# A change to a kernel

A Trainium2 kernel in raw Bass. Each change is traced through the code before it is run; then its result is given, and at the end why.

## The inputs

From the reference program:

~~~python
kernel_name = 'mk_early_fusion_embed_d1_tok_img1024_r4_b71e93'
~~~

The reference program's inputs, by name, type and shape:

~~~text
x: float32 [64, 3, 64, 64]
x_txt: int32 [64, 128]
L0_tok_W: float32 [256, 768]
L0_txt_emb0: float32 [5000, 256]
L0_txt_emb1: float32 [5000, 64]
L0_txt_emb2: float32 [40000, 16]
L0_txt_emb3: float32 [217735, 4]
L0_txt_W0: float32 [256, 256]
L0_txt_W1: float32 [256, 64]
L0_txt_W2: float32 [256, 16]
L0_txt_W3: float32 [256, 4]
L0_attn_W_in: float32 [256, 256]
L0_attn_W_router: float32 [4, 256]
L0_attn_W_kv: float32 [256, 256]
L0_attn_W_beta: float32 [128, 256]
L0_attn_b_beta: float32 [4, 32]
L0_attn_W_q: float32 [32, 256]
L0_attn_W_out: float32 [256, 32]
L0_ffn_gate_w: float32 [8, 256]
L0_ffn_down_w: float32 [8, 64, 256]
L0_ffn_down_b: float32 [8, 64]
L0_ffn_up_w: float32 [8, 256, 64]
L0_ffn_up_b: float32 [8, 256]
~~~

## The kernel

This version passes the check below. Parts that the changes do not touch are left out, as marked.

~~~python
from contextlib import ExitStack
import concourse.bass as bass
from concourse import mybir
P = 128
ALU = mybir.AluOpType
ACT = mybir.ActivationFunctionType
AX = mybir.AxisListType
F32 = mybir.dt.float32
I32 = mybir.dt.int32
U32 = mybir.dt.uint32
ds = bass.ds
EPS_LN = 1e-5
PRIMED = 1
def early_fusion_kernel(nc, patches, wtok, idx, embs, wtxt, w_in, w_proj, b_beta, w_out,
# ... lines 15 to 17 left out
    B, T, D = out.shape
    DK = D // P
    NS = w_out.shape[1 - 1] // 4
    NP = w_proj.shape[2]
    TG = GT // B
    NT = GT // P
    NG = T // TG
    TG_TXT = TXT_TILES // NT
    TILES = NG * NT
    NB = P // NS
    KO, VO, BO, QO = 0, P, 2 * P, 3 * P
    OPW = 3 * P + NS
    LO = OPW
    SLOTS = B // NB
    UA = 2 * NB
    XM = 4
    E = up_b.shape[0]
    C = w_down.shape[3]
    ROWS = [e.shape[0] for e in embs]
    WID = [e.shape[1] for e in embs]
    COL = [sum(WID[:i]) for i in range(5)]
    XW = COL[4]
    LOW = [sum(ROWS[:i]) for i in range(4)]
    XS = 4
    XK = [(0, P), (P, P), (2 * P, XW - 2 * P)]
# ... lines 43 to 49 stand in the diff
    gate_d = nc.dram_tensor("gate_dram", [B, T + 1, P], F32).ap()
    sq_d = nc.dram_tensor("sq_dram", [B, T + 1, P], F32).ap()
    topi = nc.dram_tensor("top_index_dram", [B, 2], U32).ap()
    with ExitStack() as whole:
        def sb(ctx, name, shape, dt=F32):
            return ctx.enter_context(nc.sbuf_tensor(name, shape, dt))
        def sem(name):
            return whole.enter_context(nc.semaphore(name))
        ps = whole.enter_context(nc.psum_tensor("ps", [P, 8, 512], F32))
        EARLY = IG * FK * GT
        held = sb(whole, "held", [P, EARLY + TILES * D])
        early = held[:, 0:EARLY]
        H = held[:, EARLY:EARLY + TILES * D].rearrange("p (k d) -> p k d", d=D)
        sm = sb(whole, "sm", [P, TILES, NB])
        primed = {name: sem(name) for name in (
            "h_ps", "xnT_ps", "xcatT_ready", "p2_ps", "opb_ready", "p1_ps", "xpT_ready", "kss_ready",
            "p2_read_act", "kn_ready", "kqT_read", "tanh_ready", "xt_ps", "xt_read", "sum_ready", "z_ready",
# ... lines 67 to 70 left out
                for s in primed.values():
                    sp.sem_inc(s, PRIMED)
        turns_dve, turns_pool = sem("turns_dve"), sem("turns_pool")
        ident = sb(whole, "ident", [P, P])
        fold = sb(whole, "fold", [P, B])
        eps_t = sb(whole, "eps_t", [P, 1])
        wout_sb, wout_in = sb(whole, "wout_sb", [P, D]), sem("wout_in")
        scan = whole.enter_context(ExitStack())
        consts_sb, consts_in = sb(scan, "consts_sb", [P, 4, P]), sem("consts_in")
        spread_v, spread_b, mask = consts_sb[:, 0, :], [consts_sb[:, 1 + X, :] for X in range(2)], consts_sb[:, 3, :]
        KV = sb(scan, "KV", [P, 2, TG, XM, P])
        KT_COL = 2 * TG * SLOTS
        KT_AT = EARLY - 5 * NB * KT_COL
        KT = early[:, KT_AT:EARLY].rearrange("p (g n v t s) -> p g n v t s", v=2, g=5, n=NB, t=TG)
        def key_columns(v, t, s):
            at = KT_AT + (v * TG + t) * SLOTS + s
# ... lines 87 to 104 stand in the diff
                             ).then_inc(ops_in[v], 16)
            for X in range(2):
                sp.dma_start(KV[32 * X + 48:32 * X + 52, v].rearrange("p t x f -> p t (x f)"),
                             beta_d[:, ds(b * TG, TG), 4 * X:4 * X + 4].rearrange(
                                 "(g a) t s f -> a g t (s f)", a=2)[0]).then_inc(ops_in[v], 16)
        with ExitStack() as ctx:
            patch_sb = early.rearrange("p (g k t) -> p g k t", g=IG, k=FK)
            wtok_sb = sb(ctx, "wtok_sb", [P, FK, D])
            wtxt_sb = sb(ctx, "wtxt_sb", [P, 3, D])
            win_sb = sb(ctx, "win_sb", [P, DK, D])
            wproj_sb = sb(ctx, "wproj_sb", [P, DK, NP])
            bb_sb = sb(ctx, "bb_sb", [P, P])
            idx_sb = sb(ctx, "idx_sb", [P, TXT_TILES], I32)
            idx_f = sb(ctx, "idx_f", [P, TXT_TILES])
            below = sb(ctx, "below", [P, TXT_TILES])
            rel = sb(ctx, "rel", [P, 4, TXT_TILES], I32)
# ... lines 121 to 127 left out
            xn = KV[:, 1, 0:2].rearrange("p t x f -> p (t x f)").rearrange("p (j d) -> p j d", j=NT)
            xnT, sg, xpT = (KV[:, 1, 2 * k:2 * k + 2].rearrange("p k x f -> p k (x f)") for k in (1, 2, 3))
# ... lines 130 to 135 left out
            qT = sb(ctx, "qT", [NS, 2, NB, TG, SLOTS])
# ... lines 137 to 145 left out
            P1_PS = ps[:, 6:6 + DK, :]
            P2_PS = ps[:, 4:4 + NT, :]
            weights_in, idx_in, wtok_in = sem("weights_in"), sem("idx_in"), sem("wtok_in")
            patch_in = [sem(f"patch_in{g}") for g in range(IG)]
            masks_step, masks_ready = sem("masks_step"), sem("masks_ready")
            idx_step, rel_ready = sem("idx_step"), sem("rel_ready")
            patch_h = sem("patch_h")
            xcat_clear, rel_staged = sem("xcat_clear"), sem("rel_staged")
            gathered = [sem(f"gathered{u}") for u in range(XS)]
            xcatT_ps, xcatT_ready = sem("xcatT_ps"), primed["xcatT_ready"]
            h_ps, h_ready = primed["h_ps"], sem("h_ready")
            stats_ready, mv_ready, std_ready, rstd_ready = (sem("stats_ready"), sem("mv_ready"),
                                                            sem("std_ready"), sem("rstd_ready"))
            xn_ready, xnT_ps, xnT_ready = sem("xn_ready"), primed["xnT_ps"], sem("xnT_ready")
            p1_ps, sg_ready, xpT_ready = primed["p1_ps"], sem("sg_ready"), primed["xpT_ready"]
            p2_ps, p2_read_act, kn_ready = primed["p2_ps"], primed["p2_read_act"], primed["kn_ready"]
# ... lines 162 to 168 stand in the diff
            STORES = 16 * 2 * NT
            def store(sp, n, u):
                sp.wait_ge(kn_ready, n + 1 + PRIMED)
                sp.wait_ge(opb_ready, n + 1 + PRIMED)
                for j in range(NT):
                    for tp in range(2):
                        sp.dma_start(kvb_d[:, ds(n * TG + (2 * j + tp), 1)].rearrange("q o s f -> q (o s) f"),
                                     opb[B * tp:B * tp + B, u, j, 0:3 * P]).then_inc(opb_stored[u], 16)
            def store_columns(sp, n, u):
                sp.wait_ge(kqT_read, n + 1 + PRIMED)
                sp.dma_start(keyT_d[:, :, :, ds(n * TG, TG)].rearrange("g n j t s -> (n j) g (t s)"),
# ... lines 180 to 196 stand in the diff
                    sp.dma_start(idx_sb[:], idx).then_inc(idx_in, 16)
                    sp.dma_start(wtok_sb[:], wtok).then_inc(wtok_in, 16)
                    for g in range(IG):
                        sp.dma_start(patch_sb[:, g], patches[g]).then_inc(patch_in[g], 16)
                    for k, (c0, n) in enumerate(XK):
                        sp.dma_start(wtxt_sb[0:n, k, :], wtxt[c0:c0 + n, :]).then_inc(weights_in, 16)
                    sp.dma_start(win_sb[:], w_in).then_inc(weights_in, 16)
                    sp.dma_start(wproj_sb[:], w_proj).then_inc(weights_in, 16)
                    sp.dma_start(bb_sb[:], b_beta).then_inc(weights_in, 16)
# ... lines 206 to 217 stand in the diff
                    nc.gpsimd.memset(fold[:], 0.0).then_inc(masks_step, 1)
                    nc.gpsimd.memset(eps_t[:], EPS_LN).then_inc(masks_ready, 1)
                    pool.wait_ge(masks_step, 2)
                    nc.gpsimd.affine_select(out=ident[:], in_=ident[:], compare_op=ALU.not_equal, fill=1.0,
                                            base=0, pattern=[[-1, P]], channel_multiplier=1).then_inc(masks_ready, 1)
                    nc.gpsimd.affine_select(out=fold[:], in_=fold[:], compare_op=ALU.not_equal, fill=1.0,
                                            base=0, pattern=[[-1, B]], channel_multiplier=1).then_inc(masks_step, 1)
                    pool.wait_ge(masks_step, 3)
                    nc.gpsimd.affine_select(out=fold[:], in_=fold[:], compare_op=ALU.not_equal, fill=1.0,
                                            base=-B, pattern=[[-1, B]], channel_multiplier=1).then_inc(masks_ready, 1)
                    def gather(n, u):
                        pool.wait_ge(xcat_clear, n + 1)
                        pool.wait_ge(rel_staged, n + 1)
                        pool.sem_inc(turns_pool, 1)
                        for j in range(NT):
                            for t in range(4):
# ... lines 234 to 241 left out
                def _(dve):
# ... lines 243 to 246 left out
                    for t in range(4):
# ... lines 248 to 250 left out
                        nc.vector.scalar_tensor_tensor(rel[:, t, :], idx_f[:], float(LOW[t]), below[:],
                                                       ALU.subtract, ALU.add).then_inc(rel_ready, 1)
# ... lines 253 to 259 left out
                    nc.vector.memset(KV[:, 0], 0.0).then_inc(kv_clear, 1)
# ... lines 261 to 291 left out
                    def group(n, u, text, again, last):
# ... lines 293 to 295 left out
                        if not last:
# ... lines 297 to 303 left out
                        if not last:
# ... lines 305 to 309 left out
                        nc.vector.tensor_reduce(
                            kss[:].rearrange("p j n -> p (j n)"),
                            ksq[:].rearrange("p j (n i) -> p (j n) i", n=NB), AX.X, ALU.add).then_inc(kss_ready, 1)
                        dve.wait_ge(p2_read_act, n + 1 + PRIMED)
                        dve.wait_ge(opb_ready, n + PRIMED)
                        nc.vector.tensor_tensor(
                            beta_in[:], P2_PS[:, :, BO:BO + P], bb_sb[:].unsqueeze(1).to_broadcast([P, NT, P]),
                            ALU.add).then_inc(beta_in_ready, 1)
                        nc.vector.tensor_copy(router_lg[:, ds(n * NT, NT), :], P2_PS[:, :, LO:LO + NB])
                        dve.wait_ge(knorm_ready, n + 1)
                        nc.vector.tensor_scalar(knorm[:], knorm[:], 1e-6, None, ALU.add).then_inc(knorm_step, 1)
# ... lines 321 to 323 left out
                        nc.vector.scalar_tensor_tensor(
                            opb[:, u % 2, :, KO:KO + P].rearrange("p j (n i) -> p j n i", n=NB),
                            P2_PS[:, :, KO:KO + P].rearrange("p j (n i) -> p j n i", n=NB), -1.0,
                            knorm[:].unsqueeze(3).to_broadcast([P, NT, NB, NS]), ALU.mult, ALU.mult).then_inc(kn_ready, 1)
# ... lines 328 to 332 left out
                    for n in range(TG_TXT - XS, NG):
                        group(n, n % XS, n < TG_TXT, False, n == NG - 1)
                @block.scalar
                def _(act):
# ... lines 337 to 343 left out
                    def group(n, u, text, last):
# ... lines 345 to 347 left out
                        if not last:
# ... lines 349 to 351 left out
                        nc.scalar.activation(ksq[:], P2_PS[:, :, KO:KO + P], ACT.Square).then_inc(ksq_ready, 1)
                        act.wait_ge(opb_stored[u], (n - u) * (STORES // 2) + PRIMED)
                        nc.scalar.activation(opb[:, u, :, VO:VO + P], P2_PS[:, :, VO:VO + P], ACT.Copy)
                        nc.scalar.activation(opb[:, u, :, QO:QO + NS], P2_PS[:, :, QO:QO + NS],
                                             ACT.Copy).then_inc(p2_read_act, 1)
                        act.wait_ge(kss_ready, n + 1 + PRIMED)
                        act.wait_ge(kn_ready, n + PRIMED)
                        nc.scalar.activation(knorm[:], kss[:], ACT.Sqrt).then_inc(knorm_ready, 1)
                        if not last:
                            turned(n + 1)
                        act.wait_ge(beta_in_ready, n + 1)
                        nc.scalar.activation(opb[:, u, :, BO:BO + P], beta_in[:], ACT.Sigmoid).then_inc(opb_ready, 1)
                        if text:
                            act.wait_ge(h_ps, n + 1 + PRIMED)
                            nc.scalar.activation(H[:, ds((n + IG) * NT, NT), :], H_PS, ACT.Copy).then_inc(h_ready, 1)
                        act.wait_ge(kqT_ps, n + 1)
                        act.wait_ge(kqT_stored[u], (n - u) * 16 + PRIMED)
                        nc.scalar.activation(kT[:, u].rearrange("p g t s -> p t g s"),
                                             ps[:, 4, :].rearrange("p (t g s) -> p t g s", t=TG, g=NB), ACT.Copy)
                        nc.scalar.activation(qT[:, u].rearrange("p g t s -> p t g s"),
                                             ps[0:NS, 5, :].rearrange("p (t g s) -> p t g s", t=TG, g=NB),
                                             ACT.Copy).then_inc(kqT_read, 1)
# ... lines 374 to 383 stand in the diff
                            H[:, g * NT:(g + 1) * NT, :],
                            ps[:, 4 * g:4 * g + 2, :].rearrange("p k (j d) -> p (k j) d", d=D),
                            ACT.Copy).then_inc(h_ready, 1)
                        if g == 0:
                            act.wait_ge(masks_ready, 3)
                            norm_std(0)
                    turned(0)
                    with act.Fori(0, TG_TXT // 2) as i:
                        for u in range(2):
                            group(i * 2 + u, u, True, False)
                    for n in range(TG_TXT, NG):
                        group(n, n % 2, False, n == NG - 1)
                @block.tensor
                def _(pe):
                    pe.wait_ge(wtok_in, 16)
                    for g in range(IG):
# ... lines 400 to 435 left out
                    def group(n, u, text, text_after, last):
# ... lines 437 to 457 left out
                        if not last:
# ... lines 459 to 466 left out
                        for j in range(NT):
                            nc.tensor.transpose(ps[:, 4, j * P:(j + 1) * P], opb[:, u % 2, j, KO:KO + P], ident[:])
                            mm = nc.tensor.transpose(ps[0:NS, 5, j * P:(j + 1) * P], opb[:, u % 2, j, QO:QO + NS],
                                                     ident[:])
                        mm.then_inc(kqT_ps, 1)
                    norm_transpose(0, False)
                    text_start(0, 0)
                    with pe.Fori(0, TG_TXT // XS - 1) as i:
                        for u in range(XS):
                            group(i * XS + u, u, True, True, False)
                    for n in range(TG_TXT - XS, NG):
                        group(n, n % XS, n < TG_TXT, n + 1 < TG_TXT, n == NG - 1)
            router_step, route_ready, route_ps = sem("router_step"), sem("route_ready"), sem("route_ps")
            logits_centred, exp_ready, routeT_ready = sem("logits_centred"), sem("exp_ready"), sem("routeT_ready")
            route_out = sem("route_out")
            CT = TILES // 3
            with nc.Block() as block:
                @block.sync
# ... lines 485 to 499 stand in the diff
                            for tp in range(2):
                                sp.dma_start(
                                    route_d[:, CT * k:CT * k + CT, :, tp, h].rearrange("g k n s -> (k n) g s"),
                                    routeT[0:NB * CT, k, h, B * tp:B * tp + B].rearrange("p (g s) -> p g s", g=NB)
                                ).then_inc(route_out, 16)
                    sp.wait_ge(route_out, 16 * 12)
                @block.gpsimd
                def _(pool):
                    pool.wait_ge(patch_h, IG)
                    nc.gpsimd.memset(KT, 0.0).then_inc(kt_clear, 1)
                    pool.wait_ge(p2_ps, NG + PRIMED)
                    nc.gpsimd.memset(KV[:, 1], 0.0).then_inc(kv_clear, 1)
                @block.scalar
                def _(act):
                    act.wait_ge(logits_centred, 1)
                    nc.scalar.activation(ex[:], ex[:], ACT.Exp).then_inc(exp_ready, 1)
                @block.vector
                def _(dve):
# ... lines 518 to 528 left out
                    for m in range(4):
                        for n in range(m + 1, 4):
                            link(nc.vector.tensor_tensor(cmp[:], router_lg[:, :, m], router_lg[:, :, n], ALU.is_ge))
                            link(nc.vector.tensor_tensor(rank[:, :, n], rank[:, :, n], cmp[:], ALU.add))
                            link(nc.vector.scalar_tensor_tensor(rank[:, :, m], rank[:, :, m], 1.0, cmp[:],
                                                                ALU.add, ALU.subtract))
                    link(nc.vector.tensor_scalar(rank[:], rank[:], 2.0, None, ALU.is_lt))
                    dve.wait_ge(exp_ready, 1)
                    link(nc.vector.tensor_reduce(tot[:], ex[:], AX.X, ALU.add))
# ... lines 538 to 541 left out
                    link(nc.vector.tensor_reduce(tot[:], ex[:], AX.X, ALU.add))
                    link(nc.vector.tensor_scalar(tot[:], tot[:], 1e-8, None, ALU.add))
# ... lines 544 to 546 left out
                    for k in range(3):
                        dve.wait_ge(route_ps, k + 1)
                        nc.vector.tensor_copy(routeT[0:NB * CT, k, 0, :], ps[0:NB * CT, k, 0:P]).then_inc(routeT_ready, 1)
                        nc.vector.tensor_scalar(routeT[0:NB * CT, k, 1, :], ps[0:NB * CT, k, 0:P], -1.0, 1.0,
                                                ALU.mult, ALU.add).then_inc(routeT_ready, 1)
# ... lines 552 to 558 left out
        with scan:
            S = sb(scan, "S", [P, SLOTS * P])
            keep = sb(scan, "keep", [P, SLOTS * P])
            decayed = sb(scan, "decayed", [P, 2, UNIT])
            brep = sb(scan, "brep", [P, 2, 2, 2 * UNIT])
            route = sb(scan, "route", [P, 2, TG // 2, NB, 2, 2, SLOTS])
            delta = sb(scan, "delta", [P, XM, TG, P])
            seen = sb(scan, "seen", [P, NT, P])
            seen_in, seen_step, seen_ready, gate_out = sem("seen_in"), sem("seen_step"), sem("seen_ready"), sem("gate_out")
            state_ready, r_ps, delta_ready, flushed = (sem("state_ready"), sem("r_ps"), sem("delta_ready"),
                                                       [primed[f"sq_out{q}"] for q in range(2)])
            zero16, zero16_ready = sb(scan, "zero16", [P, UNIT], mybir.dt.bfloat16), sem("zero16_ready")
            arg_open = [sem(f"arg_open{a}") for a in range(2)]
            beta_ps, decay_a, seed_b, decayed_ready = sem("beta_ps"), sem("decay_a"), sem("seed_b"), sem("decayed_ready")
            round_ps, arg_ps, tanh_ready = sem("round_ps"), sem("arg_ps"), primed["tanh_ready"]
            scaled_ready, keep_ready = sem("scaled_ready"), sem("keep_ready")
            route_in = [sem(f"route_in{v}") for v in range(2)]
            brep_in = [sem(f"brep_in{q}") for q in range(2)]
# ... lines 577 to 592 stand in the diff
                    def load_route(b, v):
                        for g in range(NB):
                            sp.dma_start(
                                route[NS * g:NS * g + NS, v].rearrange("p k n t h s -> p (k n t h s)"),
                                route_d[ds(g, 1), ds(b * (TG // 2), TG // 2)].rearrange(
                                    "g k n t h s -> g (k n t h s)").to_broadcast([NS, 2 * TG * NB * SLOTS])).then_inc(
                                        route_in[v], 16)
                    def load_brep(k, q):
                        for g in range(NB):
                            sp.dma_start(
                                brep[NS * g:NS * g + NS, q],
                                beta_d[2 * g + 1:2 * g + 2, ds(k * 2, 2)].rearrange("o t s f -> o t (s f)").to_broadcast(
                                    [NS, 2, 2 * UNIT])).then_inc(brep_in[q], 16)
                    def flush(w, q, steps):
                        for c in range(4):
                            sp.dma_start(
                                sq_d[:, ds(w * 4, steps)].rearrange("(g a x k) t f -> a k g x (t f)", a=2, x=XM, k=2)[
# ... lines 610 to 621 left out
                    def store_gate(b):
                        sp.wait_ge(seen_ready, b + 1)
                        for tp in range(2):
                            sp.dma_start(gate_d[:, ds(b * TG, TG), :].rearrange("b (j tp) f -> tp b j f", tp=2)[tp],
                                         seen[B * tp:B * tp + B]).then_inc(gate_out, 16)
                    def batch(b, v, first, last):
                        for p in range(4):
                            if not (last and p >= 2):
                                sp.wait_ge(decayed_ready, b * 16 + (4 * p + 4))
                                load_brep(b * 4 + (p + 2), p % 2)
                            if p % 2:
                                sp.wait_ge(delta_ready, b * 16 + (8 * (p // 2) + 8))
                                flush(b * 2 + p // 2, p // 2, 4)
                            if p == 0 and not first:
                                load_seen(b - 1)
                            if p == 2 and not first:
# ... lines 638 to 651 stand in the diff
                    for q in range(2):
                        load_brep(q, q)
                    sp.wait_ge(kv_clear, 2)
                    for v in range(2):
                        batch(v, v, v == 0, False)
                    with sp.Fori(1, BODIES - 1) as i:
                        for v in range(2):
                            batch(i * 2 + v, v, False, False)
                    batch(T // TG - 2, 0, False, False)
                    batch(T // TG - 1, 1, False, True)
                    load_seen(T // TG - 1)
                    store_gate(T // TG - 1)
                    sp.wait_ge(gate_out, 32 * (T // TG))
                    sp.wait_ge(delta_ready, 2 * T + 2)
                    flush(T // 4, 0, 1)
                    sp.wait_ge(flushed[0], 64 * (T // 8 + 1) + PRIMED)
                    sp.wait_ge(flushed[1], 64 * (T // 8) + PRIMED)
# ... lines 669 to 681 stand in the diff
                        for r in range(BODY):
                            if r % 2 == 0:
                                pool.wait_ge(brep_in[(r // 2) % 2], i * 256 + 64 * (r // 4 + 1))
                            if r % TG == 0:
                                pool.wait_ge(route_in[r // TG], i * 64 + 64)
                            for X in range(2):
                                step(i * BODY + r, r, X)
                    with pool.Fori(0, BODIES) as i:
                        body(i)
                @block.scalar
                def _(act):
                    def step(t, X):
                        act.wait_ge(decayed_ready, t * 2 + (X + 1))
                        act.wait_ge(arg_open[1], t * 2 + (X + 1))
                        nc.scalar.activation(ARG[1][X], decayed[:, X], ACT.Copy).then_inc(seed_b, 1)
                        act.wait_ge(arg_ps, t * 2 + (X + 1))
                        nc.scalar.activation(NEW[1][X], ARG[1][X], ACT.Tanh).then_inc(tanh_ready, 1)
                        act.wait_ge(state_ready, t * 4 + (2 * X + 4))
                        nc.scalar.activation(NEW[0][X], ARG[0][X], ACT.Tanh).then_inc(tanh_ready, 1)
# ... lines 701 to 703 left out
                        act.wait_ge(seen_step, b + 1)
                        nc.scalar.activation(seen[:], seen[:], ACT.Identity, bias=1.0).then_inc(seen_ready, 1)
                    def body(i, first):
                        for r in range(BODY):
                            for X in range(2):
                                step(i * BODY + r, X)
                            if r % TG == TG - 3 and not (first and r < TG):
                                output_gate(i * 2 + (r // TG - 1))
                    body(0, True)
                    with act.Fori(1, BODIES) as i:
                        body(i, False)
                    output_gate(T // TG - 1)
                @block.tensor
                def _(pe):
                    def retrieve(t, r, X):
                        pe.wait_ge(state_ready, t * 4 + (2 * X + 2))
# ... lines 720 to 728 stand in the diff
                        nc.tensor.matmul(R[X], spread_v, KV[:, r // TG, r % TG, 2 * X:2 * X + 2, :].rearrange(
                            "p m f -> p (m f)"), start=True, stop=False)
                    def spread_beta(r, X):
                        nc.tensor.matmul(BETA, spread_b[X], KV[:, r // TG, r % TG].rearrange("p x f -> p (x f)"),
                                         start=True, stop=True).then_inc(beta_ps, 1)
                    def open_arg(a, X):
                        nc.tensor.matmul(ARG[a][X], zero16[:, 0:P], zero16[:], start=True, stop=False).then_inc(
                            arg_open[a], 1)
                    def outer(t, r, X):
                        pe.wait_ge(delta_ready, t * 2 + (X + 1))
                        pe.wait_ge(decay_a, t * 2 + (X + 1))
                        pe.wait_ge(seed_b, t * 2 + (X + 1))
                        for k in range(2):
                            for m in range(2):
                                for a in range(2):
                                    c = 2 * a + k
                                    u = 2 * m + k
                                    mm = nc.tensor.matmul(
                                        ARG[a][X][:, u * P:(u + 1) * P],
                                        KV[32 * c:32 * c + 16, r // TG, r % TG, 2 * X + m, :],
# ... lines 749 to 754 left out
                    def body(i, last):
                        for r in range(BODY):
                            t = i * BODY + r
                            tail = last and r == BODY - 1
                            nxt = (r + 1) % BODY
                            for X in range(2):
# ... lines 761 to 769 left out
                                if X == 0 and nxt % TG == 0 and not tail:
                                    v = nxt // TG
                                    pe.wait_ge(ops_in[v], (i + (1 if v == 0 else 0)) * OPS_PER_BATCH + OPS_PER_BATCH)
# ... lines 773 to 775 left out
                    pe.wait_ge(ops_in[0], OPS_PER_BATCH)
# ... lines 777 to 783 left out
                    pe.wait_ge(ops_in[0], (T // BODY) * OPS_PER_BATCH + 64)
                    for X in range(2):
                        retrieve(T, 0, X)
                @block.vector
                def _(dve):
                    def decay(t, X):
                        dve.wait_ge(state_ready, t * 4 + (2 * X + 2))
                        dve.wait_ge(beta_ps, t * 2 + (X + 1))
                        dve.wait_ge(arg_open[0], t * 2 + (X + 1))
                        nc.vector.tensor_tensor(ARG[0][X], BETA, S[:, at(0, X)], ALU.mult).then_inc(decay_a, 1)
                    def residual(t, r, X):
                        dve.wait_ge(r_ps, t * 2 + (X + 1))
                        nc.vector.tensor_tensor(
                            delta[:, 2 * X:2 * X + 2, r % TG, :], R[X].rearrange("p (m f) -> p m f", m=2),
                            mask.unsqueeze(1).to_broadcast([P, 2, P]), ALU.mult).then_inc(delta_ready, 1)
                    def scaled(t, r, a, X):
# ... lines 800 to 818 stand in the diff
                            if r % TG == 0:
                                dve.wait_ge(route_in[r // TG], i * 64 + 64)
                            half(t, r, 0, (t, 1), False)
                            if (r + 1) % 4 == 0:
                                q = ((r + 1) // 4) % 2
                                dve.wait_ge(flushed[q], i * 128 + (64 * ((r + 1) // 8) + PRIMED))
                            half(t, r, 1, (t + 1, 0), last and r == BODY - 1)
                    for X in range(2):
                        for a in (1, 0):
                            nc.vector.memset(S[:, at(a, X)], 0.0).then_inc(state_ready, 1)
                    nc.vector.memset(zero16[:], 0.0).then_inc(zero16_ready, 1)
                    dve.wait_ge(consts_in, 16)
                    decay(0, 0)
                    residual(0, 0, 0)
                    with dve.Fori(0, BODIES - 1) as i:
                        body(i, False)
                    body(BODIES - 1, True)
                    residual(T, 0, 1)
        after = whole.enter_context(ExitStack())
        spare_sb = early[:, 0:T * NS]
# ... lines 839 to 846 left out
        with ExitStack() as ctx:
            sq, gate, z = (early[:, k * 2 * UNIT:(k + 1) * 2 * UNIT].rearrange("p (u j f) -> p u j f", u=2, j=NT)
                           for k in range(3))
            zT = early[:, 6 * UNIT:7 * UNIT].rearrange("p (j c) -> p j c", j=NT)
            xn = early[:, 7 * UNIT:11 * UNIT].rearrange("p (u j d) -> p u j d", u=2, j=NT)
# ... lines 852 to 865 left out
            def groups(eng, turn):
                for g in range(2):
                    turn(g, g, g == 0, False)
                with eng.Fori(1, NG // 2 - 1) as i:
                    for u in range(2):
                        turn(i * 2 + u, u, False, False)
                for u in range(2):
                    turn(NG - 2 + u, u, False, u == 1)
            with nc.Block() as block:
                @block.sync
                def _(sp):
# ... lines 877 to 894 left out
                    with sp.Fori(1, NG // 2) as i:
# ... lines 896 to 900 left out
                def _(pool):
                    def block_output(g, u):
# ... lines 903 to 909 left out
                        nc.gpsimd.tensor_tensor(
                            z[:, u].rearrange("p j (n i) -> p j n i", n=NB),
                            z[:, u].rearrange("p j (n i) -> p j n i", n=NB),
                            sm[:, ds(g * NT, NT), :].unsqueeze(3).to_broadcast([P, NT, NB, NS]),
# ... lines 914 to 916 left out
                    with pool.Fori(1, NG // 2) as i:
# ... lines 918 to 920 left out
                def _(act):
# ... lines 922 to 932 left out
                    def turn(g, u, first, last):
                        if not last:
# ... lines 935 to 953 left out
                    turned(NG - 1)
                @block.vector
                def _(dve):
                    def turn(g, u, first, last):
                        hg = H[:, ds(g * NT, NT), :].rearrange("p (q k) d -> p q k d", k=2)
                        dve.wait_ge(y_ps, g + 1)
                        nc.vector.tensor_tensor(hg, hg, ps[:, 2 + 2 * u:4 + 2 * u, :].rearrange(
                            "p k (q d) -> p q k d", d=D), ALU.add).then_inc(h2_ready, 1)
# ... lines 962 to 986 left out
                def _(pe):
# ... lines 988 to 1011 left out
                    def time_sum(u, first, last):
                        for j in range(NT):
                            mm = nc.tensor.matmul(ps[0:B, 1, 0:D], fold[:], xn[:, u, j, :],
                                                  start=(first and j == 0), stop=(last and j == NT - 1))
                        mm.then_inc(pool_ps, 1)
                    def turn(g, u, first, last):
                        if not last:
# ... lines 1019 to 1021 left out
                        if not last:
# ... lines 1023 to 1029 left out
                    transposes(NG - 1, (NG - 1) % 2)
                    time_sum((NG - 1) % 2, False, True)
        with ExitStack() as ctx:
            spare = spare_sb
            used = [0]
            def reuse(pattern, *shape):
# ... lines 1036 to 1038 left out
                at = used[0]
                used[0] += n
                a = spare[:, at:at + n]
# ... lines 1042 to 1070 left out
            with nc.Block() as block:
# ... lines 1072 to 1113 left out
                def _(dve):
# ... lines 1115 to 1134 left out
                    link(nc.vector.tensor_reduce(gsum[:], gex[:], AX.X, ALU.add))
                    link(nc.vector.reciprocal(gsum[:], gsum[:]))
                    link(nc.vector.tensor_scalar(tex[:], tex[:], gsum[:], None, ALU.mult))
                    link(nc.vector.tensor_reduce(tsum[:], tex[:], AX.X, ALU.add))
                    link(nc.vector.tensor_scalar(tsum[:], tsum[:], 1e-8, None, ALU.add))
# ... lines 1140 to 1147 left out
                    nc.vector.tensor_tensor(dense[:, 0, :], dense[:, 0, :], dense[:, 1, :],
                                            ALU.add).then_inc(dense_ready, 1)
# ... lines 1150 to 1178 left out
            def up_operands(b, s, k, e):
                rows = slice(C * k, C * k + C)
# ... lines 1181 to 1195 left out
            with nc.Block() as block:
# ... lines 1197 to 1212 left out
                def _(dve):
# ... lines 1214 to 1221 left out
                    def evacuate(b, s):
                        dve.wait_ge(up_ps, b + 1)
                        nc.vector.tensor_scalar(
                            XT[:, 1, ds(b, 1), :].rearrange("p o t -> p (o t)"), ps[:, 4 + 2 * (s % 2) + 1, 0:T],
                            column(ubT[:, 1], b), None, ALU.add).then_inc(out_read_dve, 1)
# ... lines 1227 to 1289 left out
        with nc.Block() as block:
# ... lines 1291 to 1295 left out
            def _(act):
# ... lines 1297 to 1303 left out
                with act.Fori(1, NG // 2) as i:
# ... lines 1305 to 1307 left out
            def _(pe):
# ... lines 1309 to 1320 left out
                with pe.Fori(1, NG // 2) as i:
# ... lines 1322 to 1324 left out
            def _(dve):
                with dve.Fori(0, NG // 2) as i:
                    for u in range(2):
# ... lines 1328 to 1330 left out
                        nc.vector.tensor_tensor(
                            hg, hg, ps[:, 2 * u:2 * u + 2, :].rearrange("p k (j d) -> p (k j) d", d=D),
                            ALU.add).then_inc(sum_ready, 1)
            @block.sync
            def _(sp):
                with sp.Fori(0, NG) as g:
# ... lines 1337 to 1341 left out
                sp.wait_ge(stored, 16 * 2 * NG)
def kernel(x, x_txt, L0_tok_W, L0_txt_emb0, L0_txt_emb1, L0_txt_emb2, L0_txt_emb3, L0_txt_W0, L0_txt_W1,
# ... lines 1344 to 1354 left out
    T = G * G + x_txt.shape[1]
    NB, NS = L0_attn_b_beta.shape
# ... lines 1357 to 1361 left out
    kv = A(L0_attn_W_kv).reshape(NB, 2, NS, -1)
    wb = A(L0_attn_W_beta).reshape(NB, NS, -1)
    proj = np.concatenate([kv[:, 0].reshape(NB * NS, -1), kv[:, 1].reshape(NB * NS, -1), wb.reshape(NB * NS, -1),
# ... lines 1365 to 1371 left out
        for X in range(2):
            consts[32 * X + 48 + g, 1 + X, 32 * g:32 * g + 32] = 1.0
    up = A(L0_ffn_up_w).transpose(2, 0, 1)
    arrays = {
# ... lines 1376 to 1382 left out
        "b_beta": np.broadcast_to(A(L0_attn_b_beta).reshape(1, NB * NS), (128, NB * NS)),
# ... lines 1384 to 1394 left out
    for name, a in arrays.items():
        a = np.ascontiguousarray(a)
        feed[f"{name}_dram"] = a
        aps[name] = nc.dram_tensor(f"{name}_dram", a.shape, mybir.dt.from_np(a.dtype), kind="ExternalInput").ap()
    out = nc.dram_tensor("out_dram", (B, T, D), F32, kind="ExternalOutput").ap()
# ... lines 1400 to 1403 left out
~~~

## The check

Each version is built for the chip and then run in the instruction-level simulator with its race detector on. The run must end, and the outputs must be finite and agree with the reference within bounds. A version can fail by a data race, a semaphore race, a deadlock, NaN or inf, wrong values, a read of memory that it has not written, or a refusal by the build. The simulator fills memory that was never written with NaN and refuses most reads of bytes that still belong to an earlier tile.

## Change 1, to the kernel above

~~~diff
--- before.py
+++ after.py
@@ -43,7 +43,6 @@
     UNIT = 4 * P
     kvb_d = nc.dram_tensor("kvb_dram", [UA, T, SLOTS // 2, 3 * P], F32).ap()
     beta_d = nc.dram_tensor("beta_dram", [UA, T, SLOTS // 2, P], F32).ap()
-    keys_d = nc.dram_tensor("keys_dram", [4, NB, NB, T, XM, P], F32).ap()
     keyT_d = nc.dram_tensor("keyT_dram", [NB, NB, NS, T, SLOTS], F32).ap()
     qT_d = nc.dram_tensor("qT_dram", [NB, NS, T + 1, SLOTS], F32).ap()
     route_d = nc.dram_tensor("route_dram", [NB, TILES, NB, 2, 2, SLOTS], F32).ap()
@@ -87,18 +86,21 @@
             return held[:, at:at + 31 * KT_COL + 1:KT_COL]
         kv_clear, kt_clear, zero_filled = sem("kv_clear"), sem("kt_clear"), sem("zero_filled")
         ops_in = [sem(f"ops_in{v}") for v in range(2)]
-        OPS_PER_BATCH = 16 * 16
+        OPS_PER_BATCH = 16 * 28
         def load_key_columns(sp, b, v):
             for g in range(NB):
                 sp.dma_start(KT[NS * g:NS * g + NS, g, :, v].rearrange("p n t s -> p n (t s)"),
                              keyT_d[g, :, :, ds(b * TG, TG)].rearrange("n j t s -> j n (t s)")).then_inc(ops_in[v], 16)
                 sp.dma_start(KT[NS * g:NS * g + NS, NB, g, v].rearrange("p t s -> p (t s)"),
                              qT_d[g, :, ds(b * TG, TG)].rearrange("j t s -> j (t s)")).then_inc(ops_in[v], 16)
-        def load_key_rows(sp, b, v):
-            for c in range(4):
-                sp.dma_start(KV[32 * c:32 * c + 16, v].rearrange("p t x f -> p (t x f)"),
-                             keys_d[c, :, :, ds(b * TG, TG)].rearrange("g n t x f -> (g n) (t x f)")).then_inc(
-                                 ops_in[v], 16)
+        def load_key_rows(sp, b, v, quadrants):
+            for c in quadrants:
+                for g in range(NB):
+                    p0 = 32 * c + NB * g
+                    sp.dma_start(KV[p0:p0 + NB, v, :, :, NS * g:NS * g + NS].rearrange("p t x f -> p (t x) f"),
+                                 kvb_d[2 * g + c // 2, ds(b * TG, TG), :, KO:KO + P].rearrange(
+                                     "t (x k) (n j) -> k n (t x) j", k=2, n=NB)[c % 2]).then_inc(ops_in[v], 16)
+        def load_value_rows(sp, b, v):
             for k in range(2):
                 sp.dma_start(KV[16 + UA * k:16 + UA * k + UA, v].rearrange("p t x f -> p (t x) f"),
                              kvb_d[:, ds(b * TG, TG), :, VO:VO + P].rearrange("q t (x k) f -> k q (t x) f", k=2)[k]
@@ -162,7 +164,7 @@
             knorm_ready, knorm_step = sem("knorm_ready"), sem("knorm_step")
             kqT_ps, kqT_read = sem("kqT_ps"), primed["kqT_read"]
             kqT_stored = [primed[f"kqT_stored{u}"] for u in range(2)]
-            expanded = sem("expanded")
+            compacted = sem("compacted")
             ksq_ready, kss_ready, beta_in_ready = sem("ksq_ready"), primed["kss_ready"], sem("beta_in_ready")
             opb_ready = primed["opb_ready"]
             opb_stored = [primed[f"opb_stored{u}"] for u in range(2)]
@@ -180,17 +182,11 @@
                              kT[:, u].rearrange("p g t s -> p g (t s)")).then_inc(kqT_stored[u], 16)
                 sp.dma_start(qT_d[:, :, ds(n * TG + 1, TG)].rearrange("g j t s -> j g (t s)"),
                              qT[:, u].rearrange("p g t s -> p g (t s)")).then_inc(kqT_stored[u], 16)
-            def expand(sp, n, u):
+            def compact(sp, n, u):
                 sp.wait_ge(opb_stored[u], (n - u) * (STORES // 2) + STORES + PRIMED)
                 sp.dma_start(beta_d[:, ds(n * TG, TG)].rearrange("q t s f -> q (t s) f"),
                              kvb_d[:, ds(n * TG, TG), :, BO:BO + P].rearrange("q t s f -> q (t s) f")).then_inc(
-                                 expanded, 16)
-                for c in range(4):
-                    for g in range(NB):
-                        sp.dma_start(
-                            keys_d[c, g, :, ds(n * TG, TG), :, NS * g:NS * g + NS].rearrange("n t x j -> (t x) n j"),
-                            kvb_d[2 * g + c // 2, ds(n * TG, TG), :, KO:KO + P].rearrange(
-                                "t (x k) (n j) -> k (t x) n j", k=2, n=NB)[c % 2]).then_inc(expanded, 16)
+                                 compacted, 16)
             with nc.Block() as block:
                 @block.sync
                 def _(sp):
@@ -206,12 +202,14 @@
                     sp.dma_start(consts_sb[:], consts).then_inc(consts_in, 16)
                     store(sp, 0, 0)
                     store_columns(sp, 0, 0)
-                    sp.wait_ge(zero_filled, 16 * (NG + 1))
                     with sp.Fori(0, NG // 2 - 1) as i:
                         for u in range(2):
                             store(sp, i * 2 + (u + 1), 1 - u)
                             store_columns(sp, i * 2 + (u + 1), 1 - u)
-                            expand(sp, i * 2 + u, u)
+                            compact(sp, i * 2 + u, u)
+                    sp.wait_ge(zero_filled, 16)
+                    load_key_rows(sp, 0, 0, range(4))
+                    load_value_rows(sp, 0, 0)
                 @block.gpsimd
                 def _(pool):
                     nc.gpsimd.memset(ident[:], 0.0).then_inc(masks_step, 1)
@@ -374,10 +372,6 @@
                     act.wait_ge(kv_clear, 1)
                     act.dma_start(qT_d[:, :, 0, :].rearrange("g j s -> (g j) s"),
                                   KV[:, 0, 0, 0, 0:SLOTS]).then_inc(zero_filled, 16)
-                    for g in range(NG):
-                        act.dma_start(
-                            keys_d[:, :, :, g * TG:g * TG + TG].rearrange("c g n t x f -> (c g n) (t x f)"),
-                            KV[0:64, 0].rearrange("p t x f -> p (t x f)")).then_inc(zero_filled, 16)
                     for g in range(IG):
                         act.wait_ge(patch_h, g + 1)
                         nc.scalar.activation(
@@ -485,15 +479,14 @@
                 def _(sp):
                     store(sp, NG - 1, 1)
                     store_columns(sp, NG - 1, 1)
-                    expand(sp, NG - 2, 0)
-                    expand(sp, NG - 1, 1)
+                    compact(sp, NG - 2, 0)
+                    compact(sp, NG - 1, 1)
                     sp.dma_start(wout_sb[:], w_out).then_inc(wout_in, 16)
-                    sp.wait_ge(expanded, 16 * 17 * NG)
+                    sp.wait_ge(compacted, 16 * NG)
                     for u in range(2):
                         sp.wait_ge(kqT_stored[u], 16 * NG + PRIMED)
                     sp.wait_ge(kt_clear, 1)
                     load_key_columns(sp, 0, 0)
-                    load_key_rows(sp, 0, 0)
                     for k in range(3):
                         sp.wait_ge(routeT_ready, 2 * k + 2)
                         for h in range(2):
@@ -577,16 +570,21 @@
             BODY = 2 * TG
             BODIES = T // BODY
             def at(a, X):
-                return slice((2 * a + X) * UNIT, (2 * a + X + 1) * UNIT)
+                u = 2 * X + (1 - a if X == 0 else a)
+                return slice(u * UNIT, u * UNIT + UNIT)
+            def of_half(X):
+                return slice(2 * X * UNIT, 2 * X * UNIT + 2 * UNIT)
             def grouped(x):
                 return x.rearrange("p (s n i) -> p s n i", n=NB, i=NS)
             def weight(r, h, a, X):
                 w = route[:, r // TG, (r % TG) // 2, :, r % 2, h, 8 * a + 4 * X:8 * a + 4 * X + 4]
                 return w.rearrange("p n s -> p s n").unsqueeze(3).to_broadcast([P, 4, NB, NS])
             R = [ps[:, X, 0:2 * P] for X in range(2)]
-            ARG = [[ps[:, 2 + 2 * a + X, :] for X in range(2)] for a in range(2)]
+            ARG = [[ps[:, 2 + X, :] for X in range(2)], [ps[:, 5 + 2 * X, :] for X in range(2)]]
             NEW = [[ps[:, 6, :] for X in range(2)], ARG[1]]
-            BETA = ps[:, 7, :]
+            BETA = ps[:, 4, :]
+            def new_half(X):
+                return ps[:, 5 + X:7 + X, :].rearrange("p k f -> p (k f)")
             with nc.Block() as block:
                 @block.sync
                 def _(sp):
@@ -638,14 +636,16 @@
                                 store_gate(b - 1)
                             if p == 0:
                                 sp.wait_ge(state_ready, b * 32 + 4)
-                                if last:
-                                    for g in range(NB):
-                                        sp.dma_start(KT[NS * g:NS * g + NS, NB, g, 1 - v, 0, :],
-                                                     qT_d[g, :, T, :]).then_inc(ops_in[1 - v], 16)
-                                else:
-                                    load_key_columns(sp, b + 1, 1 - v)
-                            if p == 1 and not last:
-                                load_key_rows(sp, b + 1, 1 - v)
+                                if not last:
+                                    load_key_rows(sp, b + 1, 1 - v, (0, 1, 2))
+                                    load_value_rows(sp, b + 1, 1 - v)
+                            if p == 1 and last:
+                                for g in range(NB):
+                                    sp.dma_start(KT[NS * g:NS * g + NS, NB, g, 1 - v, 0, :],
+                                                 qT_d[g, :, T, :]).then_inc(ops_in[1 - v], 16)
+                            elif p == 1:
+                                load_key_rows(sp, b + 1, 1 - v, (3,))
+                                load_key_columns(sp, b + 1, 1 - v)
                             if p == 2 and not last:
                                 load_route(b + 1, 1 - v)
                     load_route(0, 0)
@@ -669,13 +669,11 @@
                 @block.gpsimd
                 def _(pool):
                     def step(t, r, X):
-                        pool.wait_ge(state_ready, t * 4 + (2 * X + 1))
+                        pool.wait_ge(state_ready, t * 4 + (2 * X + 2))
                         nc.gpsimd.tensor_tensor(
                             decayed[:, X], S[:, at(1, X)],
                             brep[:, (r // 2) % 2, r % 2, X * UNIT:(X + 1) * UNIT], ALU.mult).then_inc(decayed_ready, 1)
                         for a in (1, 0):
-                            if a == 0:
-                                pool.wait_ge(state_ready, t * 4 + (2 * X + 2))
                             nc.gpsimd.tensor_tensor(grouped(keep[:, at(a, X)]), grouped(S[:, at(a, X)]),
                                                     weight(r, 1, a, X), ALU.mult).then_inc(keep_ready, 1)
                     def body(i):
@@ -720,9 +718,10 @@
                         for m in range(2):
                             for c in range(4):
                                 s = 8 * (c // 2) + 4 * X + 2 * m + c % 2
+                                f0 = at(c // 2, X).start + (2 * m + c % 2) * P
                                 mm = nc.tensor.matmul(
                                     ps[32 * c:32 * c + 32, X, m * P:(m + 1) * P],
-                                    key_columns(r // TG, r % TG, s), S[:, s * P:(s + 1) * P], start=False,
+                                    key_columns(r // TG, r % TG, s), S[:, f0:f0 + P], start=False,
                                     stop=(m == 1))
                         mm.then_inc(r_ps, 1)
                     def seed_value(r, X):
@@ -800,19 +799,18 @@
                         dve.wait_ge(tanh_ready, t * 4 + (2 * X + (1 if a else 2) + PRIMED))
                         nc.vector.tensor_tensor(grouped(NEW[a][X]), grouped(NEW[a][X]), weight(r, 0, a, X),
                                                 ALU.mult).then_inc(scaled_ready, 1)
-                    def new_state(t, a, X):
-                        dve.wait_ge(scaled_ready, t * 4 + (2 * X + (1 if a else 2)))
-                        dve.wait_ge(keep_ready, t * 4 + (2 * X + (1 if a else 2)))
-                        nc.vector.tensor_tensor(S[:, at(a, X)], NEW[a][X], keep[:, at(a, X)],
-                                                ALU.add).then_inc(state_ready, 1)
+                    def new_state(t, X):
+                        dve.wait_ge(scaled_ready, t * 4 + (2 * X + 2))
+                        dve.wait_ge(keep_ready, t * 4 + (2 * X + 2))
+                        nc.vector.tensor_tensor(S[:, of_half(X)], new_half(X), keep[:, of_half(X)],
+                                                ALU.add).then_inc(state_ready, 2)
                     def half(t, r, X, other, last):
                         scaled(t, r, 1, X)
                         if not last:
                             decay(*other)
                         residual(other[0], r + (1 if X else 0), 1 - X)
                         scaled(t, r, 0, X)
-                        new_state(t, 1, X)
-                        new_state(t, 0, X)
+                        new_state(t, X)
                     def body(i, last):
                         for r in range(BODY):
                             t = i * BODY + r
~~~

### Trace

1. Hunks in order.
- `keys_d` is dropped.
- `OPS_PER_BATCH` goes from 16*16 to 16*28. `load_key_rows` takes `quadrants` and reads `kvb_d` directly. A new `load_value_rows` holds the value and beta loads.
- `expanded` becomes `compacted`.
- `expand` becomes `compact`, with only the `kvb_d` to `beta_d` copy left.
- Sync, first block: the loop calls `compact`, then waits `zero_filled` 16, then loads key and value rows of batch 0 into `KV[:, 0]`.
- Scalar: the NG zero fills of `keys_d` go.
- Sync, second block: waits `compacted` 16*NG and no longer loads the rows.
- `at`, `of_half`, `ARG`, `BETA`, `new_half`: a new S order and new PSUM banks.
- `batch`: the key-row loads of quadrants 0, 1 and 2 and the value rows move to p = 0, column loads to p = 1.
- Pool waits, the `retrieve` slice, and a merged `new_state` with an increment of 2.

2. Sizes. `spread_b` uses `32 * g`, so NS = 32 and NB = 4. Slots run to 8+4+2+1 = 15, so SLOTS = 16, B = 64, UA = 8. `state_ready, b * 32 + 4` at four per step gives TG = 8, hence BODY = 16 and NT = 4.

3. Does the operand count match? Columns: 4 groups × 2 = 8 DMAs. Key rows: 4 quadrants × 4 = 16. Value rows: 2. Beta rows: 2. That is 28. Batch 0 gets 20 in the first block and 8 from `load_key_columns(sp, 0, 0)` in the second. The tail adds 4 × 16 = 64, and the tensor queue waits `(T // BODY) * OPS_PER_BATCH + 64`. The counts agree.

4. Are the key-row shapes right? The destination is `KV[p0:p0 + NB, v, :, :, NS*g:...]`, shape [4, 32, 32] after `(t x)`. The source `t (x k) (n j) -> k n (t x) j` has x step 2*384 and t step 8*384 = 4 × (2*384), so `(t x)` merges, giving [4, 32, 32]. Row 32c + 4g + n with columns 32g to 32g+31 is where the old `keys_d[c, g, n]` put them. Off-diagonal columns now rest on the zeros of `nc.vector.memset(KV[:, 0], 0.0)` and `nc.gpsimd.memset(KV[:, 1], 0.0)`. Whether an omitted line borrows `KV[:, 0]` later cannot be seen; the printed borrowers use `KV[:, 1]`.

5. Is `KV[:, 0]` free when the first block loads it? Scalar waits `kv_clear` 1, then its `qT_d` DMA reads `KV[:, 0, 0, 0, 0:SLOTS]` and adds 16 to `zero_filled`. Sync waits 16. Memset and reader are both complete, so the destination is safe.

6. Is the `kvb_d` source complete for group 0? `store(0, 0)` issues 8 DMAs, 128 counts on `opb_stored[0]`. `compact(0, 0)` waits 0 + 128 + PRIMED. In the loop, i=0, u=0 runs `store(1, 1)`, `store_columns`, `compact(0, 0)`; `store(2, 0)` comes afterwards, so group 2 cannot fill that count. Keys and values read landed bytes.

7. Is the `beta_d` source complete for group 0? `load_value_rows` is not only values: its body continues with `beta_d[:, ds(b * TG, TG), 4 * X:4 * X + 4]` into `KV[32 * X + 48:32 * X + 52, v]`. The call `load_value_rows(sp, 0, 0)` therefore reads `beta_d[:, 0:8]`. The writer is the DMA in `compact(0, 0)`, whose only completion signal is `.then_inc(compacted, 16)`. The first wait on it is `sp.wait_ge(compacted, 16 * NG)`, in the second block, after this read was issued. The old code had `sp.wait_ge(expanded, 16 * 17 * NG)` ahead of `load_key_rows(sp, 0, 0)`, which contained the beta part.

8. Could something else order that pair? The waits on sync between them are `kn_ready`, `opb_ready`, `kqT_read`, `opb_stored` and `zero_filled`. The `opb_stored` counts belong to stores of `opb` into `kvb_d`; `zero_filled` belongs to a scalar-queue DMA into `qT_d`. None is raised by the `beta_d` copy. Both DMAs go out on the sync queue, but the Trainium skill's DMA page says two DMAs on one queue are not ordered for a read after a write, and that the first one's completion semaphore must be waited on. That page also says a semaphore increment is a strongly ordered write behind earlier writes of its SDMA engine, so a later store's count may in practice trail the copy on shared engines. Yet the same page says completion is not FIFO per issuing engine, so this is no named order. In time the copy is old by then; that makes stale data unlikely, not ordered. The suspicion stands: an unordered DRAM write and read of `beta_d`.

9. PSUM banks. R is 0 and 1, `ARG[0]` is 2 and 3, BETA is 4, `ARG[1]` is 5 and 7, `NEW[0]` is 6. `new_half(0)` is 5, 6 and `of_half(0)` is `at(1,0)`, `at(0,0)`. `new_half(1)` is 6, 7 and `of_half(1)` is `at(0,1)`, `at(1,1)`. The orders match. The add has one PSUM input and one SBUF input, legal on VectorE.

10. State counts. Four memsets give 4; each `new_state` adds 2. Step t half 0 gives 4t+6, half 1 gives 4t+8. Scalar's `NEW[0][0]` waits 4t+4, the previous half 1, which has finished reading bank 6; `NEW[0][1]` waits 4t+6, after half 0. Pool waits 4t+2 and 4t+4, met at t=0 by the memsets and later by the same half of step t-1, so `keep` is not overwritten under a read. No cycle: the add needs `scaled_ready` and `keep_ready` of step t only. The Trainium skill says compute semaphores increment by 1; whether a builder enforces this for the increment of 2 is not shown, so no refusal is claimed.

11. `retrieve`: `f0 = at(c // 2, X).start + (2m + c % 2) * P` names the same slot s in the new order. The tensor lines that place `open_arg` are left out; any state wait they carry is still reached, since the count passes every value.

12. `batch`, b=1, v=1: loads into `KV[:, 0]` at p = 0 follow `state_ready` 36, the end of step 7, so the outer products of batch 0 are done. For b=0 the target is `KV[:, 1]`, behind `kv_clear` 2. By the last batch every group's `compacted` count was awaited in the second block, so only batch 0's beta read is exposed.

13. Weighing. The recurrence rewrite, the counts and the shapes hold. The early `load_value_rows(sp, 0, 0)` reads `beta_d` with no wait on `compacted`, on every schedule and before the scan begins. The forecast is a data race on `beta_d` in DRAM; the remaining chance is that the detector takes later completions on that queue as ordering it.

Verdict before the run: it fails with a data race (chance of passing: 27 in 100).

### Result

The version passed the check. It also gave the right result on a Trainium2 chip.

## Why change 1 passed

A near version failed with a data race:

~~~text
RaceCondition: Single-core race (core 0)
WRITE(KV) without proper synchronization with prior op READ(KV) that updates zero_filled to 16, but this WRITE only waited on zero_filled >= 0. Both are SDMA packets (numbered per (queue, engine) ring, over the whole run, in the order their producers registered them): prior is packets on HWDGE queue of Activation (qActDynamicHW) engines 0,1,2,3,4,5,6,7,8,9,10,11,12,13,14,15 (#0 on engine 0); current is packets on HWDGE queue of SP (qSPDynamicHW) engines 0,1,2,3 (#197 on engine 0): different DMA queues, and nothing but a waited semaphore orders packets across queues. Remedy: wait the earlier DM [cut]
[cut]
~~~

From that version to this one:

~~~diff
--- before.py
+++ after.py
@@ -208,4 +208,5 @@
                             store_columns(sp, i * 2 + (u + 1), 1 - u)
                             compact(sp, i * 2 + u, u)
+                    sp.wait_ge(zero_filled, 16)
                     load_key_rows(sp, 0, 0, range(4))
                     load_value_rows(sp, 0, 0)
@@ -483,5 +484,4 @@
                     sp.dma_start(wout_sb[:], w_out).then_inc(wout_in, 16)
                     sp.wait_ge(compacted, 16 * NG)
-                    sp.wait_ge(zero_filled, 16)
                     for u in range(2):
                         sp.wait_ge(kqT_stored[u], 16 * NG + PRIMED)
@@ -637,16 +637,16 @@
                             if p == 0:
                                 sp.wait_ge(state_ready, b * 32 + 4)
-                            if p == 3 and last:
+                                if not last:
+                                    load_key_rows(sp, b + 1, 1 - v, (0, 1, 2))
+                                    load_value_rows(sp, b + 1, 1 - v)
+                            if p == 1 and last:
                                 for g in range(NB):
                                     sp.dma_start(KT[NS * g:NS * g + NS, NB, g, 1 - v, 0, :],
                                                  qT_d[g, :, T, :]).then_inc(ops_in[1 - v], 16)
-                            elif p == 3:
+                            elif p == 1:
+                                load_key_rows(sp, b + 1, 1 - v, (3,))
                                 load_key_columns(sp, b + 1, 1 - v)
-                            elif not last:
-                                load_key_rows(sp, b + 1, 1 - v, ((0, 1), (2,), (3,))[p])
-                                if p == 1:
-                                    load_value_rows(sp, b + 1, 1 - v)
-                                if p == 2:
-                                    load_route(b + 1, 1 - v)
+                            if p == 2 and not last:
+                                load_route(b + 1, 1 - v)
                     load_route(0, 0)
                     for q in range(2):
~~~

The riskiest spot is the early load of batch 0 into `KV[:, 0]`, because scalar's `qT_d` DMA reads `KV[:, 0, 0, 0, 0:SLOTS]` on another queue. The near version issued `load_key_rows(sp, 0, 0, range(4))` first and waited `sp.wait_ge(zero_filled, 16)` only in the second block. Its message names a READ(KV) that updates `zero_filled` to 16 and a WRITE(KV) from SP on engines 0 to 3, where "this WRITE only waited on zero_filled >= 0". The write is likely a key-row DMA, whose outer dimension is 4. Here the same wait stands directly before the loads. The message states the deciding rule: only a waited semaphore orders packets across queues.

The `beta_d` read needs no wait on `compacted`. The DMA page makes a semaphore increment a strongly ordered write, landing after every earlier write of its SDMA engine. `compact(0, 0)` precedes `store(2, 0)` on SP. Both have an outer dimension of 8 against 8 or 64, so by that page's rule both use k = 8, the lowest eight engines. `compact(2, 0)` then waits `opb_stored[0]` for 256 + PRIMED, the full count of stores 0 and 2, before the load is issued.

The trace in hindsight. Step 8 went wrong. It noted that an increment trails earlier writes of its engine, then set this aside because "completion is not FIFO per issuing engine". That warning concerns DMAs with different engine sets, such as k = 1 after k = 16; the sets here were never worked out. The `q` dimension of 8 in `compact` and in `store`, and the wait `(n - u) * (STORES // 2) + STORES + PRIMED` at n = 2, show the order. Step 7's missing wait on `compacted` is a fact, but not a race. The last clause of step 12, "so only batch 0's beta read is exposed", and step 13 inherited the error.

Step 5 closed the near version's fault correctly. Step 11 says the count "passes every value"; after the four memsets it moves by 2 and skips odd values, though a `wait_ge` is still met. Step 10 left the increment of 2 open: the overview says compute semaphores increment by 1, while this build and the chip run accepted 2.

To carry over. When a DMA load is moved ahead of its explicit completion wait, look for a waited later DMA on the same queue that covers the same SDMA engines, since its strongly ordered increment also covers the earlier write. Across queues, the load's engine must know the earlier DMA complete before it issues the load, as here through the wait on `zero_filled`.
